# A change to a kernel

A Trainium2 kernel in raw Bass. Each change is traced through the code before it is run; then its result is given, and at the end why.

## The inputs

From the reference program:

~~~python
kernel_name = 'mk_macaron_d1_jaxref_r4_5c4b86'
~~~

The reference program's inputs, by name, type and shape:

~~~text
L0_attn_x: float32 [2, 2048, 256]
L0_attn_W_dq: float32 [256, 64]
L0_attn_W_uq: float32 [64, 256]
L0_attn_W_dkv: float32 [256, 64]
L0_attn_W_uk: float32 [64, 256]
L0_attn_W_uv: float32 [64, 256]
L0_attn_W_o: float32 [256, 256]
L0_ffn_wqkv: float32 [2, 256, 1536]
L0_ffn_q_scale: float32 [2, 64]
L0_ffn_k_scale: float32 [2, 64]
L0_ffn_wo: float32 [2, 512, 256]
L0_ffn_ln_g: float32 [2, 256]
L0_ffn_ln_b: float32 [2, 256]
L0_ffn_w1: float32 [2, 256, 1364]
L0_ffn_b1: float32 [2, 1364]
L0_ffn_w2: float32 [2, 682, 256]
L0_ffn_b2: float32 [2, 256]
~~~

## The kernel

This version passes the check below. Parts that the changes do not touch are left out, as marked.

~~~python
from contextlib import ExitStack
import numpy as np
import concourse.bass as bass
from concourse import mybir
F32 = mybir.dt.float32
BF16 = mybir.dt.bfloat16
ALU = mybir.AluOpType
ACT = mybir.ActivationFunctionType
AX = mybir.AxisListType
P = 128
B, N, D = 2, 2048, 256
KD = D // P
DEPTH = 2
LH, LD = 8, 64
# ... lines 15 to 23 left out
BLK = 512
NB = B * N // BLK
BPB = N // BLK
# ... lines 27 to 37 left out
WIDTH = N + 1
def local_attention_tables():
    half = np.arange(0, LD, 2, dtype=np.float32)
# ... lines 41 to 52 left out
def shape_constants():
    i, j = np.arange(P)[:, None], np.arange(P)[None, :]
    ident = (i == j).astype(np.float32)
# ... lines 56 to 58 left out
    before = np.where(i > j, NEG, 0.0)
# ... lines 60 to 65 left out
C_ID, C_MEAN, C_CQ, C_CK, C_LOCAL, C_FIRST, C_PICK = (k * P for k in (0, 1, 2, 3, 4, 6, 8))
NCONST = 9 * P
def macaron(nc, x, W_dq, W_uq, W_dkv, W_uk, W_uv, W_o, wqkv, q_scale, k_scale, wo, ln_g, ln_b, w1, b1, w2, b2,
            tables, constants, out, resid, stages=None):
    ds = bass.ds
    with ExitStack() as ctx:
        def sem(name):
            return ctx.enter_context(nc.semaphore(name))
        XA = ctx.enter_context(nc.sbuf_tensor("XA", [P, KD, B * WIDTH], F32))
        XB = ctx.enter_context(nc.sbuf_tensor("XB", [P, KD, B * WIDTH], F32))
        const = ctx.enter_context(nc.sbuf_tensor("const", [P, NCONST], F32))
# ... lines 77 to 80 left out
        banks = ctx.enter_context(nc.psum_tensor("banks", [P, 8, 512], F32))
# ... lines 82 to 85 left out
            def take(self, cols, dt=F32):
                words = cols if dt == F32 else (cols + 1) // 2
                ap = arena[:, self.at:self.at + words]
                self.at += words
                assert self.at <= SPACE, self.at
                return ap if dt == F32 else ap.bitcast(dt)
        ident = const[:, C_ID:C_ID + P]
        mean_w = const[:, C_MEAN:C_MEAN + P]
# ... lines 94 to 128 left out
        mlp.at = KD * 3 * INNER + INNER // P * D + KD * 2 * HID + NC * D + 2 * NC + 3 * KD + WPB * 4 * LD + 4 * LD
# ... lines 130 to 133 left out
        G = mlp.take(2 * BLK).rearrange("p (b n) -> p b n", b=2)
# ... lines 135 to 140 left out
        WO = [cau.take(D) for _ in range(2)]
# ... lines 142 to 151 left out
        VS = [cau.take(16 * HG * VW).rearrange("p (t h n) -> p t h n", t=16, h=HG) for _ in range(2)]
# ... lines 153 to 156 left out
        STG = cau.take(2 * 16 * P, BF16).rearrange("p (s g n) -> p s g n", s=2, g=16)
        MS = cau.take(4 * P, BF16).rearrange("p (r n) -> p r n", r=4)
        MT = cau.take(BLK, BF16)
        LVE = cau.take(4)
# ... lines 161 to 169 stand in the diff
        const_in = sem("const_in")
        carrier = sem("carrier")
# ... lines 172 to 181 stand in the diff
        mlp_w = sem("mlp_w")
        attn_end = sem("attn_end")
        mlp_end = sem("mlp_end")
        tab_ready = sem("tab_ready")
        l_mean = sem("l_mean")
        l_dev = sem("l_dev")
        l_sq = sem("l_sq")
        l_var = sem("l_var")
        l_ve = sem("l_ve")
        l_rs = sem("l_rs")
        l_rt = sem("l_rt")
        l_out = sem("l_out")
# ... lines 194 to 241 left out
        c_kept = sem("c_kept")
# ... lines 243 to 253 left out
        mt_in = sem("mt_in")
        st_ready = sem("st_ready")
        e_done = sem("e_done")
        pv_done = sem("pv_done")
        acc_kept = sem("acc_kept")
# ... lines 259 to 265 stand in the diff
        for half in range(2):
            plan += [("norm", 2 * half), ("layers", half), ("join", half)]
            if half == 0:
                plan += [("norm", 1), "causal"]
        plan += ["store"]
# ... lines 271 to 273 left out
        STEPS = [(qb, kt) for qb in range(4) for kt in range(4 * qb + 4)]
# ... lines 275 to 277 left out
        def slot_plan(kind):
            if kind == END:
                return [[("flip", 3, "before"), ("norm", 3, "before"), ("out", 3, 0, "before"), ("out", 3, 1, "before")]]
            early, late = [[] for _ in STEPS], [[] for _ in STEPS]
            for qb, end in enumerate(QB_ENDS):
# ... lines 283 to 287 left out
                early[end + 2].append(("flip", qb, which))
                late[end + 2].append(("norm", qb, which))
                late[end + 3].append(("out", qb, 0, which))
                early[end + 4].append(("out", qb, 1, which))
            if kind != LAST:
                for m in range(4):
                    for hf, t in enumerate(PROJECT_AT[m]):
                        late[t].append(("project", m, hf))
                    for i, t in enumerate(TURN_AT[m]):
                        (late if early[t] else early)[t].append(("turn", m, i // 2, i % 2))
# ... lines 298 to 378 left out
        def slots(eng, slot):
            slot(FIRST, 0, 0)
            with eng.Fori(0, (B * NG - 2) // 2) as i:
# ... lines 382 to 384 left out
        def wait_alone(eng, s, value):
            eng.wait_ge(s, value)
            eng.sem_inc(carrier, 1)
        def phases(eng, what, done=None):
            for n, ph in enumerate(plan):
                name, arg = ph if isinstance(ph, tuple) else (ph, None)
# ... lines 391 to 394 left out
                        what[name](n, arg)
                eng.drain().then_inc(phase_done, 1)
                eng.wait_ge(phase_done, ENGINES * (n + 1))
        def tok(t):
# ... lines 399 to 417 stand in the diff
                    lay = ds(l, 1)
                    sp.wait_ge(attn_end, FREE + p * 4)
                    sp.dma_start(wqkv_sb, wqkv[lay].rearrange("o (k p) n -> (o p) k n", p=P)).then_inc(attn_w, 16)
                    sp.dma_start(wo_sb, wo[lay].rearrange("o (k p) n -> (o p) k n", p=P)).then_inc(attn_w, 16)
                    sp.dma_start(tab, tables.rearrange("p w s d -> p (w s d)")).then_inc(attn_w, 16)
                    H = LD // 2
                    for s, g in ((0, q_scale), (2, k_scale)):
                        row = g[lay]
                        sp.dma_start(gains[:, s, :], row.to_broadcast([P, LD])).then_inc(attn_w, 16)
                        sp.dma_start(gains[:, s + 1, 0:H], row[:, H:LD].to_broadcast([P, H])).then_inc(attn_w, 16)
                        sp.dma_start(gains[:, s + 1, H:LD], row[:, 0:H].to_broadcast([P, H])).then_inc(attn_w, 16)
                    sp.wait_ge(mlp_end, FREE + p * 4)
# ... lines 430 to 432 left out
                        sp.dma_start(w2_sb[0:z, c, :], w2[lay, a:a + z, :].rearrange("o p n -> (o p) n")).then_inc(mlp_w, 16)
                        for s in range(2):
                            sp.dma_start(b1_sb[0:z, s, c:c + 1], b1[lay, s * HID + a:s * HID + a + z].rearrange("o p -> p o")).then_inc(mlp_w, 16)
                    for dst, src in ((b2_sb, b2), (g_sb, ln_g), (lb_sb, ln_b)):
# ... lines 437 to 444 stand in the diff
                sp.dma_start(WD[:, :, DC:2 * DC], W_dkv.rearrange("(k p) n -> p k n", p=P)).then_inc(c_w, 16)
                wb = WB.rearrange("p (g n) -> p g n", g=NG)
                sp.dma_start(wb[0:DC, :, 0:64], W_uq.rearrange("c (g n) -> c g n", g=NG)).then_inc(c_w, 16)
                sp.dma_start(wb[DC:P, :, 64:128], W_uk.rearrange("c (g n) -> c g n", g=NG)).then_inc(c_w, 16)
                sp.dma_start(wb[DC:P, :, 128:192], W_uv.rearrange("c (g n) -> c g n", g=NG)).then_inc(c_w, 16)
                wov = W_o.rearrange("(g h d) n -> g h d n", h=HG, d=CD)
                def prepare(kind, v, par):
                    for m in range(4):
                        sp.wait_ge(shared_kept, turn(kind, v, ("maxima", m)) + 1)
                        for h in range(HG):
                            sp.dma_start(QT[par][KS:KS + MROWS, h, m * BLK:(m + 1) * BLK], MT[KS:KS + MROWS, :]).then_inc(mt_in, 16)
                        if m == 0:
                            for h in range(HG):
                                sp.dma_start(WO[par][32 * h:32 * h + CD, :],
                                             wov[ds(v % NG, 1), h, :, :].rearrange("o d n -> (o d) n")).then_inc(wo_in, 16)
                def slot(kind, u, par):
                    if kind != LAST:
                        prepare(kind, u + 1, 1 - par)
                prepare(PROLOGUE, 0, 0)
# ... lines 464 to 475 stand in the diff
        def _(pe):
            def mm(*a, **k):
# ... lines 478 to 508 stand in the diff
                def project(t, r, first):
                    pe.wait_ge(h_staged, W(1, t, 1))
                    for c in range(3):
# ... lines 512 to 516 left out
                        for k in range(KD):
                            last = mm(banks[:, c, :], hT[:, r % 2, k, :], wqkv_sb[:, k, c * INNER:(c + 1) * INNER],
                                      start=(k == 0), stop=(k == 1))
                        last.then_inc(qkv_ready, 1)
                def turn_p(t, r, first):
                    for g in range(4):
# ... lines 523 to 527 left out
                        for h in (0, 1):
                            for s in (0, 1):
                                c = (2 * h + s) * P
                                last = nc.tensor.transpose(banks[:, P_BANK[g], c:c + P], S[:, 2 * g + h, s * P:(s + 1) * P], ident)
                        last.then_inc(p_turned, 1)
                def turn_qk(t, r, others):
                    pe.wait_ge(k_scaled, W(1, t, 1))
                    for s in range(2):
                        if others:
                            pe.wait_ge(pt_dve if s else pt_act, W(2, t - 1, 1))
                        for g in range(4):
                            last = nc.tensor.transpose(banks[:, 5 + s, g * P:(g + 1) * P],
                                                       QK[:, s * INNER + g * P:s * INNER + (g + 1) * P], ident)
# ... lines 541 to 584 left out
                def step(s, r, a, bc, de, t0=None):
                    if a:
                        project(s, r, t0 == 0)
                    if de:
                        turn_p(s - 2, (r + 2) % 4, t0 == 2)
                    if bc:
                        turn_qk(s - 1, (r + 3) % 4, de)
                    if de:
                        turn_r(s - 2)
                        values(s - 2, (r + 2) % 4, t0 == 2)
                    if bc:
                        scores(s - 1, (r + 3) % 4, t0 == 1, de)
                    if de:
                        project_out(s - 2, (r + 2) % 4)
# ... lines 599 to 608 left out
            def mlp_phase(p):
# ... lines 610 to 654 left out
                def step(n, first, ahead):
                    pe.wait_ge(m_hn, W(2, n, 2))
                    if ahead:
                        mean(n + 1, False)
                    up(n, 0, first)
                    up(n, 1, first)
                    if ahead:
                        var(n + 1, False)
                    up(n, 2, first)
                    up(n, 3, first)
                    if ahead:
                        turn(n + 1)
                    up(n, 4, first)
                    up(n, 5, first)
                    down(n, first)
# ... lines 670 to 686 left out
            def causal(n):
# ... lines 688 to 701 left out
                def item(kind, v, par, it):
                    what = it[0]
                    if what == "project":
                        _, m, hf = it
# ... lines 706 to 712 left out
                    elif what == "turn":
                        _, m, s, hh = it
# ... lines 715 to 723 left out
                    elif what == "chunk":
                        _, i, qb, r, kc, h = it
# ... lines 726 to 743 left out
                def tail(kind, u, par, it, at):
                    _, qb = it[0:2]
# ... lines 746 to 756 left out
                    else:
# ... lines 758 to 760 left out
                        mm(shared, WO[par][:, ch * P:(ch + 1) * P], ON, start=True, stop=True).then_inc(shared_full, 1)
                def scores(u, t, hp, par, first):
# ... lines 763 to 765 left out
                    if kt == 0 and hp == 0:
                        pe.wait_ge(mt_in, 16 * FREE + u * 256 + 64 * (qb + 1))
# ... lines 768 to 778 left out
                def values(u, t, par, first):
# ... lines 780 to 785 left out
                    for h in range(HG):
                        last = mm(banks[32 * h:32 * h + VW, 6, j * P:BLK], VS[par][:, kt, h, :], PR[:, t % 2, h, 0:w],
# ... lines 788 to 808 left out
                        item(PROLOGUE, 0, 0, it)
                slots(pe, slot)
                u = B * NG - 1
                values(u, len(STEPS) - 1, u % 2, False)
# ... lines 813 to 843 stand in the diff
                def step(s, r, a, bc, de, t0=None):
                    if a:
                        for c in range(2):
                            act.wait_ge(qkv_ready, W(3, s, c + 1))
                            if t0 != 0:
                                act.wait_ge(rot_done, W(4, s - 1, 2 * c + 2))
                            nc.scalar.activation(QR[:, c * INNER:(c + 1) * INNER], banks[:, c, :], ACT.Copy).then_inc(qk_raw, 1)
                    if de:
                        for i, g in enumerate((0, 2)):
                            act.wait_ge(p_turned, W(4, s - 2, g + 1))
                            nc.scalar.activation(PT[:, g, :], banks[:, P_BANK[g], :], ACT.Copy).then_inc(pt_act, 1)
                    if bc:
                        act.wait_ge(qk_turned, W(2, s - 1, 1))
                        b5 = banks[:, 5, :].rearrange("p (g n) -> p g n", g=4)
                        qz = Qz.rearrange("p (g e) n -> p g e n", e=2)
                        for e in range(2):
                            sl = slice(64 * e, 64 * e + 64)
                            nc.scalar.activation(qz[sl, :, e, :], b5[sl], ACT.Copy).then_inc(q_saved, 1)
                    if de:
                        act.wait_ge(r_ready, W(1, s - 2, 1))
                        if t0 != 2:
                            act.wait_ge(o_normed, W(1, s - 3, 1))
                        nc.scalar.activation(RT, banks[:, 3, :], ACT.Copy).then_inc(r_kept, 1)
                    if a:
                        if t0 != 0:
                            act.wait_ge(ss_done, W(2, s - 1, 1))
                        nc.scalar.activation(SQ.rearrange("p (b n) -> p b n", b=2), banks[:, 0:2, :], ACT.Square).then_inc(sq_done, 1)
                        act.wait_ge(qkv_ready, W(3, s, 3))
                        nc.scalar.activation(V[:, r, :], banks[:, 2, :], ACT.Copy).then_inc(v_saved, 1)
                    if bc:
                        act.wait_ge(negm, W(1, s - 1, 1))
                        rn = (r + 3) % 2
                        for h in range(LH):
                            nc.scalar.activation(S[:, h, :], S[:, h, :], ACT.Exp, bias=NMX[:, h:h + 1],
                                                 scale=RN[:, rn, h:h + 1], accum_out=SUM[:, h:h + 1]).then_inc(p_done, 1)
# ... lines 879 to 886 left out
            def mlp_phase(p):
                def W(k, n, i):
                    return (p * NB + n) * k + i
                def square(n):
                    act.wait_ge(m_dev, W(2, n, 2))
                    nc.scalar.activation(DSQ, DV, ACT.Square).then_inc(m_sq, 1)
# ... lines 893 to 906 left out
                def step(n, first, ahead):
                    if ahead:
                        square(n + 1)
                    for c in range(4):
                        gelu(n, c, first)
                    if ahead:
                        affine(n + 1)
                    gelu(n, 4, first)
                    gelu(n, 5, first)
# ... lines 916 to 922 left out
            def layers(n, half):
                with act.Fori(0, DEPTH) as l:
# ... lines 925 to 931 left out
                    act.drain().then_inc(mlp_end, 1)
                    act.wait_ge(mlp_end, FREE + p * 4 + 4)
            def causal(n):
                with act.Fori(0, NB // 2) as q:
                    for r in range(2):
                        act.wait_ge(c_lat, 2 * q + r + 1)
                        nc.scalar.activation(XA[:, 0, ds(col(2 * q + r) + 1, BLK)], banks[:, r, :], ACT.Copy).then_inc(c_kept, 1)
                nc.scalar.preload_act_table(ACT.Exp)
                def item(kind, v, par, it):
# ... lines 941 to 944 left out
                    if what == "project":
                        _, m, hf = it
# ... lines 947 to 949 left out
                        nc.scalar.activation(Hs[:, :, 2 * hf:2 * hf + 2, :].rearrange("p s r n -> p r s n"),
                                             qkv[:, :, 0:128].rearrange("p r (s n) -> p r s n", s=2), ACT.Copy).then_inc(c_hi, 1)
                        t0 = 4 * m + 2 * hf
                        nc.scalar.activation(VS[par][:, t0:t0 + 2, :, 0:CD],
                                             qkv[:, :, 128:192].rearrange("p r (h d) -> p r h d", d=CD), ACT.Copy).then_inc(c_v, 1)
                    elif what == "turn":
                        _, m, s, hh = it
                        dst = (QT, KTc)[s][par]
                        nc.scalar.activation(dst[0:KS, 2 * hh:2 * hh + 2, m * BLK:(m + 1) * BLK],
                                             banks16[0:KS, 7, :].rearrange("p (h n) -> p h n", h=2), ACT.Copy).then_inc(shared_kept, 1)
                    else:
                        act.wait_ge(mt_in, 16 * FREE + v * 256 + 64 * it[1])
                        nc.scalar.activation(MT[KS:KS + MROWS, :], banks16[KS:KS + MROWS, 7, 0:BLK], ACT.Copy).then_inc(shared_kept, 1)
# ... lines 963 to 970 left out
                def keep(u, t, first):
# ... lines 972 to 975 left out
                    nc.scalar.activation(AC, banks[:, 6, :], ACT.Copy).then_inc(acc_kept, 1)
# ... lines 977 to 995 left out
        def _(dve):
            tt = nc.vector.tensor_tensor
            cp = nc.vector.tensor_copy
            def load(n):
# ... lines 1000 to 1026 stand in the diff
                tab4 = tab.rearrange("p (w n) -> p w n", w=WPB)
                def rotate(t, r, c, first):
                    dve.wait_ge(qk_raw, W(2, t, c + 1))
                    if not first:
# ... lines 1031 to 1033 left out
                    cs = tab4[:, ds(w, 1), 2 * c * LD:(2 * c + 1) * LD].to_broadcast([P, LH, LD])
                    sn = tab[:, ds(w * (4 * LD) + (2 * c + 1) * LD, LD)]
                    sl = slice(c * INNER, (c + 1) * INNER)
                    tt(T1[:, sl].rearrange("p (h n) -> p h n", h=LH), raw.rearrange("p (h n) -> p h n", h=LH), cs, ALU.mult).then_inc(rot_done, 1)
                    tt(T2[:, sl].rearrange("p (h s n) -> p h s n", h=LH, s=2),
                       raw.rearrange("p (h s n) -> p h s n", h=LH, s=2)[:, :, ::-1, :],
                       sn.rearrange("p (s n) -> p s n", s=2).unsqueeze(1).to_broadcast([P, LH, 2, LD // 2]),
                       ALU.mult).then_inc(rot_done, 1)
                def step(s, r, a, bc, de, t0=None):
                    t2, t1 = s - 2, s - 1
                    if de:
# ... lines 1045 to 1049 left out
                        cp(RX.rearrange("p (h n) -> p h n", h=LH), RS.unsqueeze(2).to_broadcast([P, LH, LD])).then_inc(r_wide, 1)
                    if a:
                        rotate(s, r, 0, t0 == 0)
                    if de:
                        for g in (1, 3):
                            dve.wait_ge(p_turned, W(4, t2, g + 1))
                            cp(PT[:, g, :], banks[:, P_BANK[g], :]).then_inc(pt_dve, 1)
                    if bc:
                        dve.wait_ge(qk_turned, W(2, t1, 2))
                        cp(KT[:, (r + 3) % 2, :, :], banks[:, 6, :].rearrange("p (g n) -> p g n", g=4)).then_inc(k_saved, 1)
# ... lines 1060 to 1068 left out
                    if de:
                        dve.wait_ge(r_kept, W(1, t2, 1))
                        dve.wait_ge(o_ready, W(1, t2, 1))
                        tt(OT.rearrange("p k n -> p (k n)"), banks[:, 7, :], RT, ALU.mult).then_inc(o_normed, 1)
                    if bc:
                        if r == 1 and t0 is None:
                            off = C_FIRST - (C_FIRST - C_LOCAL) * ((t1 % WPB + WPB - 1) // WPB)
                            cp(MC, const[:, ds(off, 2 * P)]).then_inc(mask_set, 1)
                            dve.wait_ge(mask_set, p * (NT // 4 - 1) + t1 // 4)
                        for g in range(4):
                            wait_alone(dve, s_ready, W(4, t1, g + 1))
                            for h in (0, 1):
# ... lines 1081 to 1084 left out
                                nc.vector.tensor_tensor_reduce(
                                    out=S[:, hd, :], in0=banks[:, 3 + g % 2, h * 256:(h + 1) * 256], in1=mask, scale=1.0,
                                    scalar=-3e38, op0=ALU.add, op1=ALU.max, accum_out=MX[:, hd:hd + 1]).then_inc(s_max, 1)
                        dve.wait_ge(s_max, W(8, t1, 8))
                        dve.wait_ge(rn_done, W(1, t1, 1))
                        nc.vector.scalar_tensor_tensor(out=NMX, in0=MX, scalar=-1.0, in1=RN[:, (r + 3) % 2, 0:8],
                                                       op0=ALU.mult, op1=ALU.mult).then_inc(negm, 1)
# ... lines 1092 to 1097 left out
                tt(tab.rearrange("p (w n) -> p w n", w=WPB), tab.rearrange("p (w n) -> p w n", w=WPB),
                   gains.rearrange("p s d -> p (s d)").unsqueeze(1).to_broadcast([P, WPB, 4 * LD]), ALU.mult).then_inc(tab_ready, 1)
# ... lines 1100 to 1108 left out
            def mlp_phase(p):
                def W(k, n, i):
                    return (p * NB + n) * k + i
                def dev(n):
                    dve.wait_ge(m_mean, W(1, n, 1))
                    for k in range(KD):
                        tt(DV[:, k, :], XB[:, k, ds(col(n) + 1 - k, BLK)], banks[:, 0, :], ALU.subtract).then_inc(m_dev, 1)
                def ve(n):
                    dve.wait_ge(m_var, W(1, n, 1))
                    nc.vector.tensor_scalar(VE.unsqueeze(2), banks[:, 1, 0:384].rearrange("p (r n) -> p r n", r=4)[:, :, 0:1], 1e-5, None,
                                            ALU.add).then_inc(m_ve, 1)
                def hn0(n, first):
# ... lines 1121 to 1124 left out
                    tt(HN0, DV, banks[:, 0:1, :].to_broadcast([P, KD, BLK]), ALU.mult).then_inc(m_hn0, 1)
                def gate(n, c, first):
# ... lines 1127 to 1131 left out
                    nc.vector.scalar_tensor_tensor(out=AG[0:z, c, :], in0=banks[0:z, 2 + c % 2, :], scalar=b1_sb[0:z, 0, c:c + 1],
                                                   in1=G[0:z, c % 2, :], op0=ALU.add, op1=ALU.mult).then_inc(ag_done, 1)
                def add(n):
                    for ch in range(KD):
                        dve.wait_ge(w2_ready, W(2, n, ch + 1))
                        c = ds(col(n) + 1, BLK)
                        nc.vector.scalar_tensor_tensor(out=XA[:, ch, c], in0=banks[:, 6 + ch, :], scalar=b2_sb[:, ch:ch + 1],
                                                       in1=XB[:, ch, c], op0=ALU.add, op1=ALU.add).then_inc(y_added, 1)
                def step(n, first, ahead):
                    if ahead:
                        dev(n + 1)
                    gate(n, 0, first)
                    gate(n, 1, first)
                    if ahead:
                        ve(n + 1)
                    gate(n, 2, first)
                    gate(n, 3, first)
                    if ahead:
                        hn0(n + 1, False)
                    gate(n, 4, first)
                    gate(n, 5, first)
                    add(n)
                dve.wait_ge(mlp_w, (p + 1) * 16 * (1 + 3 * NC + 6))
                dev(0)
                ve(0)
                hn0(0, True)
                step(0, True, True)
                with dve.Fori(1, NB - 1) as n:
# ... lines 1160 to 1165 stand in the diff
                    dve.drain().then_inc(attn_end, 1)
                    dve.wait_ge(attn_end, FREE + p * 4 + 4)
                    mlp_phase(p)
# ... lines 1169 to 1178 stand in the diff
                    last = cp(KTc[par][KS:KS + MROWS, :, :],
                              const[KS:KS + MROWS, C_PICK:C_PICK + HG].unsqueeze(2).to_broadcast([MROWS, HG, N]))
                last.then_inc(c_init, 1)
                stg = STG.rearrange("p s g (k d) -> p s g k d", d=CD)
# ... lines 1183 to 1186 left out
                def item(kind, v, par, it):
                    what = it[0]
                    if what == "project":
                        _, m, hf = it
                        rr = slice(2 * hf, 2 * hf + 2)
                        dve.wait_ge(c_v, v * 8 + (2 * m + hf + 1))
                        tt(R1[:, :, rr, :].rearrange("p s r n -> p r s n"), qk,
                           Hs[:, :, rr, :].rearrange("p s r n -> p r s n"), ALU.subtract).then_inc(shared_kept, 1)
                        if hf == 1:
                            dve.wait_ge(shared_kept, turn(kind, v, it) + 1)
                            cp(Ms.rearrange("p s r n -> p (s r n)"), R1.rearrange("p s r n -> p (s r n)")).then_inc(c_mid, 1)
# ... lines 1198 to 1200 left out
                            cp(stg[:, 0, :, 0:3, :], hv[:, 0].unsqueeze(2).to_broadcast([P, 16, 3, CD])).then_inc(c_placed, 1)
                            dve.wait_ge(c_mid, v * 4 + (m + 1))
                            tt(Ls.rearrange("p s r n -> p (s r n)"), R1.rearrange("p s r n -> p (s r n)"),
                               Ms.rearrange("p s r n -> p (s r n)"), ALU.subtract).then_inc(c_lo, 1)
                            cp(stg[:, 1, :, 0:4:3, :], hv[:, 1].unsqueeze(2).to_broadcast([P, 16, 2, CD])).then_inc(c_placed, 1)
                            cp(stg[:, 1, :, 5, :], hv[:, 1]).then_inc(c_placed, 1)
                            cp(stg[:, 0, :, 3:5, :], mv[:, 0].unsqueeze(2).to_broadcast([P, 16, 2, CD])).then_inc(c_placed, 1)
                            cp(stg[:, 1, :, 1:5:3, :], mv[:, 1].unsqueeze(2).to_broadcast([P, 16, 2, CD])).then_inc(c_placed, 1)
                            dve.wait_ge(c_lo, v * 4 + (m + 1))
                            cp(stg[:, 0, :, 5, :], lv[:, 0]).then_inc(c_placed, 1)
                            cp(stg[:, 1, :, 2, :], lv[:, 1]).then_inc(c_placed, 1)
                    elif what == "chunk":
                        _, i, qb, r, kc, h = it
# ... lines 1214 to 1216 left out
                    elif what == "split":
# ... lines 1218 to 1224 left out
                        cp(part[0], nm).then_inc(m_chain, 1)
                        dve.wait_ge(m_chain, v * 20 + (5 * qb + 2))
                        tt(n1, nm, part[0], ALU.subtract).then_inc(m_chain, 1)
                        dve.wait_ge(m_chain, v * 20 + (5 * qb + 3))
                        cp(part[1], n1).then_inc(m_chain, 1)
                        dve.wait_ge(m_chain, v * 20 + (5 * qb + 4))
                        tt(part[2], n1, part[1], ALU.subtract).then_inc(m_chain, 1)
                def tail(u, it, at):
                    qb = it[1]
                    dve.wait_ge(shared_full, at + 1)
                    if it[0] == "flip":
# ... lines 1236 to 1238 left out
                        cp(RC.rearrange("p (g n) -> p g n", n=VW), RS16.unsqueeze(2).to_broadcast([P, 16, VW])).then_inc(c_wide, 1)
                    elif it[0] == "norm":
                        tt(ON, AC, banks[:, 7, :], ALU.mult).then_inc(on_done, 1)
                        dve.wait_ge(on_done, u * 4 + qb + 1)
                        dve.sem_inc(shared_kept, 1)
                    else:
                        ch = it[2]
                        c = ds((u // NG) * WIDTH + 1 + qb * BLK, BLK)
                        tt(XB[:, ch, c], banks[:, 7, :], XB[:, ch, c], ALU.add).then_inc(shared_kept, 1)
# ... lines 1248 to 1262 left out
        def _(pool):
            gt = nc.gpsimd.tensor_tensor
            cp = nc.gpsimd.tensor_copy
            def load(n):
                for s in START_FREE:
                    pool.sem_inc(s, FREE)
                for s in START_FREE_DMA:
                    pool.sem_inc(s, 16 * FREE)
                for X in (XA, XB):
                    for b in range(B):
# ... lines 1273 to 1286 stand in the diff
                def stage(t, r, far):
                    if far:
                        wait_alone(pool, qkv_ready, W(3, t - 2, 3))
                    for k in range(KD):
                        last = cp(hT[:, r % 2, k, :], XA[:, k, ds(tok(t) + 1 - k, P)])
                    last.then_inc(h_staged, 1)
                def step(s, r, a, bc, de, t0=None):
                    if a and (t0 is None or t0 + 1 < NT):
                        stage(s + 1, (r + 1) % 4, t0 is None or t0 >= 1)
                    if a:
                        pool.wait_ge(rot_done, W(4, s, 4))
                        if t0 != 0:
                            pool.wait_ge(qk_turned, W(2, s - 1, 2))
                        gt(QK, T1, T2, ALU.add).then_inc(qk_sum, 1)
                        pool.wait_ge(ss_done, W(2, s, 2))
                        if de:
                            pool.wait_ge(p_done, W(8, s - 2, 8))
                        gt(RN[:, r % 2, :], SSc, half_neg[:, :], ALU.pow).then_inc(rn_done, 1)
                        pool.wait_ge(rn_done, W(1, s, 1))
                        pool.wait_ge(qk_sum, W(1, s, 1))
                        kk = QK[:, INNER:2 * INNER].rearrange("p (h n) -> p h n", h=LH)
                        gt(kk, kk, RN[:, r % 2, 8:16].unsqueeze(2).to_broadcast([P, LH, LD]), ALU.mult).then_inc(k_scaled, 1)
# ... lines 1309 to 1312 left out
                for s in range(4):
                    step(s, s, True, s >= 1, s >= 2, s)
                with pool.Fori(1, NT // 4 - 1) as q4:
                    i = 4 * q4
                    for r in range(4):
                        step(i + r, r, True, True, True)
                for s in range(NT - 4, NT):
                    step(s, s % 4, True, True, True, s)
                step(NT, 0, False, True, True)
                step(NT + 1, 1, False, False, True)
            def mlp_phase(p):
                def rsqrt(n):
                    pool.wait_ge(m_ve, p * NB + n + 1)
# ... lines 1326 to 1328 left out
            def layers(n, half):
                with pool.Fori(0, DEPTH) as l:
                    p = l + DEPTH * half
                    local(p)
                    pool.drain().then_inc(attn_end, 1)
                    wait_alone(pool, attn_end, FREE + p * 4 + 4)
                    mlp_phase(p)
                    pool.drain().then_inc(mlp_end, 1)
                    pool.wait_ge(mlp_end, FREE + p * 4 + 4)
            def causal(n):
# ... lines 1339 to 1349 left out
                pool.wait_ge(c_kept, FREE + NB)
# ... lines 1351 to 1362 left out
def kernel(**inputs):
# ... lines 1364 to 1375 left out
    resid = nc.dram_tensor("resid", (P, KD, B * WIDTH), F32, kind="Internal").ap()
# ... lines 1377 to 1379 left out
~~~

## The check

Each version is built for the chip and then run in the instruction-level simulator with its race detector on. The run must end, and the outputs must be finite and agree with the reference within bounds. A version can fail by a data race, a semaphore race, a deadlock, NaN or inf, wrong values, a read of memory that it has not written, or a refusal by the build. The simulator fills memory that was never written with NaN and refuses most reads of bytes that still belong to an earlier tile. The race detector takes semaphore waits and drains, with what follows from them, as order. Queue order serves between TensorE's matmuls and transposes, except in the row-tile case below; on another engine it does not order a compute instruction's write after an earlier compute instruction's read, whatever the distance. It also counts as data races, when nothing orders them, two engines on one PSUM bank and 32-partition quadrant, reads included; two matmuls from different row tiles of one tiling mode into one bank and quadrant; and two Pool instructions in which different Q7 cores both read or both write the same 16 partitions, the cores being counted from each operand's start partition. A wait on an engine's compute instruction covers its earlier compute instructions. Most reads of SBUF or PSUM bytes last written under another tensor's name are refused, padding included.

## Change 1, to the kernel above

~~~diff
--- before.py
+++ after.py
@@ -161,9 +161,9 @@
         LRS = cau.take(4)
         blocks = Cut()
         blocks.at = cau.at
-        XIN = blocks.take(4 * D).rearrange("p (r n) -> p r n", r=4)
-        LNV = blocks.take(KD * BLK).rearrange("p (k n) -> p k n", k=KD)
-        LNS = blocks.take(KD * BLK).rearrange("p (k n) -> p k n", k=KD)
+        XIN = [blocks.take(4 * D).rearrange("p (r n) -> p r n", r=4) for _ in range(2)]
+        LNV = [blocks.take(KD * BLK).rearrange("p (k n) -> p k n", k=KD) for _ in range(2)]
+        LNS = [blocks.take(KD * BLK).rearrange("p (k n) -> p k n", k=KD) for _ in range(2)]
         QT = [cau.take(HG * N, BF16).rearrange("p (h n) -> p h n", h=HG) for _ in range(2)]
         KTc = [cau.take(HG * N, BF16).rearrange("p (h n) -> p h n", h=HG) for _ in range(2)]
         phase_done = sem("phase_done")
@@ -172,10 +172,14 @@
         setup = sem("setup")
         x_in = sem("x_in")
         x_turned = sem("x_turned")
-        x_kept = sem("x_kept")
+        x_kept_act = sem("x_kept_act")
+        x_kept_dve = sem("x_kept_dve")
         resid_moved = sem("resid_moved")
+        resid_back = sem("resid_back")
+        joined = sem("joined")
         y_turned = sem("y_turned")
-        y_kept = sem("y_kept")
+        y_kept_act = sem("y_kept_act")
+        y_kept_dve = sem("y_kept_dve")
         y_out = sem("y_out")
         ystage = sem("ystage")
         attn_w = sem("attn_w")
@@ -259,7 +263,7 @@
         c_wide = sem("c_wide")
         on_done = sem("on_done")
         FREE = 1
-        START_FREE = [x_turned, x_kept, y_kept, y_turned, attn_end, mlp_end, l_out, c_kept]
+        START_FREE = [x_turned, x_kept_act, x_kept_dve, y_kept_act, y_kept_dve, y_turned, attn_end, mlp_end, l_out, c_kept]
         START_FREE_DMA = [y_out, mt_in]
         block = ctx.enter_context(nc.Block())
         plan = ["load"]
@@ -399,19 +403,28 @@
             return t * P + t // WPB
         def col(n):
             return n * BLK + n // BPB
+        def skewed(eng, step):
+            for j in range(2):
+                step(j, j)
+            with eng.Fori(1, NB // 2) as h:
+                for r in range(2):
+                    step(2 * h + r, r)
+            for j in range(NB, NB + 2):
+                step(j, j % 2)
         P_BANK = (5, 6, 3, 4)
         @block.sync
         def _(sp):
             def load(n):
                 sp.dma_start(const[:, :], constants).then_inc(const_in, 16)
                 xr = x.rearrange("b (m r p) d -> (b m) p r d", r=4, p=P)
-                with sp.Fori(0, NB) as i:
-                    sp.wait_ge(x_turned, FREE + i * 1)
-                    sp.dma_start(XIN, xr[ds(i, 1), :, :, :].rearrange("o p r d -> (o p) r d")).then_inc(x_in, 16)
-                sp.wait_ge(x_kept, FREE + 2 * NB)
+                with sp.Fori(0, NB // 2) as h:
+                    for r in range(2):
+                        sp.wait_ge(x_turned, FREE + 2 * h)
+                        sp.dma_start(XIN[r], xr[ds(2 * h + r, 1), :, :, :].rearrange("o p r d -> (o p) r d")).then_inc(x_in, 16)
+                sp.wait_ge(x_kept_act, FREE + NB)
+                sp.wait_ge(x_kept_dve, FREE + NB)
                 sp.wait_ge(setup, 3)
                 sp.dma_start(resid, XB[:, :, :]).then_inc(resid_moved, 16)
-                sp.wait_ge(resid_moved, 16)
             def layers(n, half):
                 with sp.Fori(0, DEPTH) as l:
                     p = l + DEPTH * half
@@ -437,8 +450,9 @@
                         for k in range(KD):
                             sp.dma_start(dst[:, k:k + 1], src[lay, k * P:(k + 1) * P].rearrange("o p -> p o")).then_inc(mlp_w, 16)
             def join(n, half):
-                sp.dma_start(XB[:, :, :], resid).then_inc(resid_moved, 16)
-                sp.wait_ge(resid_moved, 16 * (2 + 2 * half))
+                for i in range(NB):
+                    c = slice(i * BLK + i // BPB, (i + 1) * BLK + i // BPB + 1)
+                    sp.dma_start(XB[:, :, c], resid[:, :, c]).then_inc(resid_back, 16)
             def causal(n):
                 sp.wait_ge(c_init, 4)
                 sp.dma_start(WD[:, :, 0:DC], W_dq.rearrange("(k p) n -> p k n", p=P)).then_inc(c_w, 16)
@@ -464,12 +478,13 @@
                 slots(sp, slot)
                 sp.wait_ge(shared_kept, ALL_TURNS)
                 sp.dma_start(resid, XB[:, :, :]).then_inc(resid_moved, 16)
-                sp.wait_ge(resid_moved, 16 * 3)
             def store(n):
                 yr = out.rearrange("b (m r p) d -> (b m) p r d", r=4, p=P)
-                with sp.Fori(0, NB) as i:
-                    sp.wait_ge(y_kept, FREE + 2 * i + 2)
-                    sp.dma_start(yr[ds(i, 1), :, :, :].rearrange("o p r d -> (o p) r d"), XIN).then_inc(y_out, 16)
+                with sp.Fori(0, NB // 2) as h:
+                    for r in range(2):
+                        sp.wait_ge(y_kept_act, FREE + 2 * h + (r + 1))
+                        sp.wait_ge(y_kept_dve, FREE + 2 * h + (r + 1))
+                        sp.dma_start(yr[ds(2 * h + r, 1), :, :, :].rearrange("o p r d -> (o p) r d"), XIN[r]).then_inc(y_out, 16)
                 sp.wait_ge(y_out, 16 * FREE + 16 * NB)
             phases(sp, dict(load=load, layers=layers, join=join, causal=causal, store=store))
         @block.tensor
@@ -478,31 +493,42 @@
                 return nc.tensor.matmul(*a, **k)
             def load(n):
                 pe.wait_ge(const_in, 16)
-                with pe.Fori(0, NB) as i:
-                    pe.wait_ge(x_in, 16 * i + 16)
-                    pe.wait_ge(x_kept, FREE + 2 * i)
-                    for k in range(KD):
-                        for r in range(4):
-                            last = nc.tensor.transpose(banks[:, k, r * P:(r + 1) * P], XIN[:, r, k * P:(k + 1) * P], ident)
-                    last.then_inc(x_turned, 1)
+                with pe.Fori(0, NB // 2) as h:
+                    for b in range(2):
+                        pe.wait_ge(x_in, 32 * h + 16 * b + 16)
+                        pe.wait_ge(x_kept_act, FREE + 2 * h)
+                        pe.wait_ge(x_kept_dve, FREE + 2 * h)
+                        for k in range(KD):
+                            for r in range(4):
+                                last = nc.tensor.transpose(banks[:, 2 * b + k, r * P:(r + 1) * P], XIN[b][:, r, k * P:(k + 1) * P], ident)
+                        last.then_inc(x_turned, 1)
             def norm(n, q):
-                with pe.Fori(0, NB) as i:
-                    j = i + q * NB
-                    for k in range(KD):
-                        if k == 0:
-                            pe.wait_ge(l_out, FREE + j)
-                        last = mm(banks[:, 0, :], mean_w, XB[:, k, ds(col(i) + 1, BLK)], start=(k == 0), stop=(k == 1))
-                    last.then_inc(l_mean, 1)
-                    pe.wait_ge(l_sq, j + 1)
-                    for r in range(4):
+                G = q * NB
+                def step(j, r):
+                    early, late = isinstance(j, int) and j < 2, isinstance(j, int) and j >= NB
+                    if not early:
+                        pe.wait_ge(l_rs, j + (G - 1))
+                        if not (isinstance(j, int) and j + G < 3):
+                            pe.wait_ge(l_out, FREE + j + (G - 2))
+                        for k in range(4):
+                            last = nc.tensor.transpose(banks[:, 2, k * P:(k + 1) * P], LRS[:, k:k + 1].to_broadcast([P, P]), ident)
+                        last.then_inc(l_rt, 1)
+                    if not late:
+                        if not (isinstance(j, int) and j + G == 0):
+                            pe.wait_ge(l_dev, 2 * j + 2 * G)
                         for k in range(KD):
-                            last = mm(banks[:, 1, r * 96:(r + 1) * 96], LNS[:, k, r * P:(r + 1) * P], mean_w[:, 0:96],
-                                      start=(k == 0), stop=(k == 1))
-                    last.then_inc(l_var, 1)
-                    pe.wait_ge(l_rs, j + 1)
-                    for r in range(4):
-                        last = nc.tensor.transpose(banks[:, 2, r * P:(r + 1) * P], LRS[:, r:r + 1].to_broadcast([P, P]), ident)
-                    last.then_inc(l_rt, 1)
+                            last = mm(banks[:, 0, :], mean_w, XB[:, k, ds(col(j) + 1, BLK)], start=(k == 0), stop=(k == 1))
+                        last.then_inc(l_mean, 1)
+                    if not (isinstance(j, int) and j in (0, NB + 1)):
+                        pe.wait_ge(l_sq, j + G)
+                        if not (isinstance(j, int) and j + G == 1):
+                            pe.wait_ge(l_ve, j + (G - 1))
+                        for t in range(4):
+                            for k in range(KD):
+                                last = mm(banks[:, 1, t * 96:(t + 1) * 96], LNS[(r + 1) % 2][:, k, t * P:(t + 1) * P], mean_w[:, 0:96],
+                                          start=(k == 0), stop=(k == 1))
+                        last.then_inc(l_var, 1)
+                skewed(pe, step)
             def local(p):
                 def W(k, t, i):
                     return (p * NT + t) * k + i
@@ -813,31 +839,41 @@
                 for it in PLANS[END][0]:
                     tail(END, u, u % 2, it, turn(END, u + 1, it))
             def store(n):
-                with pe.Fori(0, NB) as i:
-                    pe.wait_ge(ystage, i + 1)
-                    pe.wait_ge(y_kept, FREE + 2 * i)
-                    for k in range(KD):
-                        for r in range(4):
-                            last = nc.tensor.transpose(banks[:, r // 2, (r % 2) * D + k * P:(r % 2) * D + (k + 1) * P],
-                                                       LNV[:, k, r * P:(r + 1) * P], ident)
-                    last.then_inc(y_turned, 1)
+                with pe.Fori(0, NB // 2) as h:
+                    for b in range(2):
+                        pe.wait_ge(ystage, 2 * h + b + 1)
+                        pe.wait_ge(y_kept_act, FREE + 2 * h)
+                        pe.wait_ge(y_kept_dve, FREE + 2 * h)
+                        for k in range(KD):
+                            for r in range(4):
+                                last = nc.tensor.transpose(banks[:, 2 * b + r // 2, (r % 2) * D + k * P:(r % 2) * D + (k + 1) * P],
+                                                           LNV[b][:, k, r * P:(r + 1) * P], ident)
+                        last.then_inc(y_turned, 1)
             phases(pe, dict(load=load, norm=norm, layers=layers, causal=causal, store=store))
         @block.scalar
         def _(act):
             def load(n):
-                with act.Fori(0, NB) as i:
-                    act.wait_ge(x_turned, FREE + i + 1)
-                    nc.scalar.activation(XB[:, 1, ds(col(i) + 1, BLK)], banks[:, 1, :], ACT.Copy).then_inc(x_kept, 1)
+                with act.Fori(0, NB // 2) as h:
+                    for b in range(2):
+                        act.wait_ge(x_turned, FREE + 2 * h + b + 1)
+                        nc.scalar.activation(XB[:, 1, ds(col(2 * h + b) + 1, BLK)], banks[:, 2 * b + 1, :], ACT.Copy).then_inc(x_kept_act, 1)
             def store(n):
-                with act.Fori(0, NB) as i:
-                    act.wait_ge(y_turned, FREE + i + 1)
-                    act.wait_ge(y_out, 16 * FREE + 16 * i)
-                    nc.scalar.activation(XIN[:, 2:4, :], banks[:, 1, :].rearrange("p (r n) -> p r n", r=2), ACT.Copy).then_inc(y_kept, 1)
+                with act.Fori(0, NB // 2) as h:
+                    for b in range(2):
+                        act.wait_ge(y_turned, FREE + 2 * h + b + 1)
+                        act.wait_ge(y_out, 16 * FREE + 32 * h)
+                        nc.scalar.activation(XIN[b][:, 2:4, :], banks[:, 2 * b + 1, :].rearrange("p (r n) -> p r n", r=2),
+                                             ACT.Copy).then_inc(y_kept_act, 1)
             def norm(n, q):
-                with act.Fori(0, NB) as i:
-                    j = i + q * NB
-                    act.wait_ge(l_dev, 2 * j + 2)
-                    nc.scalar.activation(LNS, LNV, ACT.Square).then_inc(l_sq, 1)
+                G = q * NB
+                def step(j, r):
+                    if isinstance(j, int) and j >= NB:
+                        return
+                    act.wait_ge(l_dev, 2 * j + (2 * G + 2))
+                    if not (isinstance(j, int) and j + G < 2):
+                        act.wait_ge(l_var, j + (G - 1))
+                    nc.scalar.activation(LNS[r], LNV[r], ACT.Square).then_inc(l_sq, 1)
+                skewed(act, step)
             def local(p):
                 def W(k, t, i):
                     return (p * NT + t) * k + i
@@ -1000,27 +1036,36 @@
                 dve.wait_ge(const_in, 16)
                 cp(maskb[:, 0, :], ident).then_inc(setup, 1)
                 cp(maskb[:, 1:3, :], const[:, C_CQ:C_CQ + 2 * P].rearrange("p (a n) -> p a n", a=2)).then_inc(setup, 1)
-                with dve.Fori(0, NB) as i:
-                    dve.wait_ge(x_turned, FREE + i + 1)
-                    cp(XB[:, 0, ds(col(i) + 1, BLK)], banks[:, 0, :]).then_inc(x_kept, 1)
+                with dve.Fori(0, NB // 2) as h:
+                    for b in range(2):
+                        dve.wait_ge(x_turned, FREE + 2 * h + b + 1)
+                        cp(XB[:, 0, ds(col(2 * h + b) + 1, BLK)], banks[:, 2 * b, :]).then_inc(x_kept_dve, 1)
             def store(n):
-                with dve.Fori(0, NB) as i:
-                    dve.wait_ge(y_turned, FREE + i + 1)
-                    dve.wait_ge(y_out, 16 * FREE + 16 * i)
-                    cp(XIN[:, 0:2, :], banks[:, 0, :].rearrange("p (r n) -> p r n", r=2)).then_inc(y_kept, 1)
+                with dve.Fori(0, NB // 2) as h:
+                    for b in range(2):
+                        dve.wait_ge(y_turned, FREE + 2 * h + b + 1)
+                        dve.wait_ge(y_out, 16 * FREE + 32 * h)
+                        cp(XIN[b][:, 0:2, :], banks[:, 2 * b, :].rearrange("p (r n) -> p r n", r=2)).then_inc(y_kept_dve, 1)
             def norm(n, q):
-                with dve.Fori(0, NB) as i:
-                    j = i + q * NB
-                    c = ds(col(i) + 1, BLK)
-                    dve.wait_ge(l_mean, j + 1)
-                    for k in range(KD):
-                        tt(LNV[:, k, :], XB[:, k, c], banks[:, 0, :], ALU.subtract).then_inc(l_dev, 1)
-                    dve.wait_ge(l_var, j + 1)
-                    nc.vector.tensor_scalar(LVE.unsqueeze(2), banks[:, 1, 0:384].rearrange("p (r n) -> p r n", r=4)[:, :, 0:1], 1e-5, None,
-                                            ALU.add).then_inc(l_ve, 1)
-                    dve.wait_ge(l_rt, j + 1)
-                    dve.wait_ge(l_dev, 2 * j + 2)
-                    tt(XA[:, :, c], LNV, banks[:, 2:3, :].to_broadcast([P, KD, BLK]), ALU.mult).then_inc(l_out, 1)
+                G = q * NB
+                def step(j, r):
+                    early, late = isinstance(j, int) and j < 2, isinstance(j, int) and j >= NB
+                    if not early:
+                        dve.wait_ge(l_rt, j + (G - 1))
+                        dve.wait_ge(l_dev, 2 * j + (2 * G - 2))
+                        tt(XA[:, :, ds(col(j - 2) + 1, BLK)], LNV[r], banks[:, 2:3, :].to_broadcast([P, KD, BLK]), ALU.mult)\
+                            .then_inc(l_out, 1)
+                    if not late:
+                        dve.wait_ge(l_mean, j + (G + 1))
+                        for k in range(KD):
+                            tt(LNV[r][:, k, :], XB[:, k, ds(col(j) + 1, BLK)], banks[:, 0, :], ALU.subtract).then_inc(l_dev, 1)
+                    if not (isinstance(j, int) and j in (0, NB + 1)):
+                        dve.wait_ge(l_var, j + G)
+                        if not (isinstance(j, int) and j + G == 1):
+                            dve.wait_ge(l_rs, j + (G - 1))
+                        nc.vector.tensor_scalar(LVE.unsqueeze(2), banks[:, 1, 0:384].rearrange("p (r n) -> p r n", r=4)[:, :, 0:1],
+                                                1e-5, None, ALU.add).then_inc(l_ve, 1)
+                skewed(dve, step)
             def local(p):
                 def W(k, t, i):
                     return (p * NT + t) * k + i
@@ -1160,6 +1205,7 @@
                     step(n, False, True)
                 step(NB - 1, False, False)
             def layers(n, half):
+                dve.wait_ge(resid_moved, 16 * (half + 1))
                 with dve.Fori(0, DEPTH) as l:
                     p = l + DEPTH * half
                     local(p)
@@ -1169,10 +1215,13 @@
                     dve.drain().then_inc(mlp_end, 1)
                     dve.wait_ge(mlp_end, FREE + p * 4 + 4)
             def join(n, half):
-                dve.wait_ge(resid_moved, 16 * (2 + 2 * half))
-                for k in range(KD):
-                    nc.vector.scalar_tensor_tensor(out=XB[:, k, :], in0=XA[:, k, :], scalar=0.5, in1=XB[:, k, :],
-                                                   op0=ALU.mult, op1=ALU.add)
+                for i in range(NB):
+                    c = slice(i * BLK + i // BPB, (i + 1) * BLK + i // BPB + 1)
+                    dve.wait_ge(resid_back, 16 * (NB * half + i + 1))
+                    if i:
+                        dve.wait_ge(joined, NB * half + i)
+                    nc.vector.scalar_tensor_tensor(out=XB[:, :, c], in0=XA[:, :, c], scalar=0.5, in1=XB[:, :, c],
+                                                   op0=ALU.mult, op1=ALU.add).then_inc(joined, 1)
             def causal(n):
                 dve.wait_ge(c_init, 3)
                 for par in range(2):
@@ -1273,14 +1322,20 @@
                         last = nc.gpsimd.memset(X[:, :, b * WIDTH:b * WIDTH + 1], 0.0)
                 nc.gpsimd.memset(half_neg[:, :], -0.5).then_inc(setup, 1)
             def norm(n, q):
-                with pool.Fori(0, NB) as i:
-                    j = i + q * NB
-                    pool.wait_ge(l_ve, j + 1)
+                G = q * NB
+                def step(j):
+                    pool.wait_ge(l_ve, j + (G + 1))
+                    if not (isinstance(j, int) and j + G == 0):
+                        wait_alone(pool, l_rt, j + G)
                     gt(LRS, LVE, half_neg[:, 0:4], ALU.pow).then_inc(l_rs, 1)
+                step(0)
+                with pool.Fori(1, NB) as j:
+                    step(j)
             def store(n):
-                with pool.Fori(0, NB) as i:
-                    pool.wait_ge(y_turned, FREE + i)
-                    cp(LNV, XB[:, :, ds(col(i) + 1, BLK)]).then_inc(ystage, 1)
+                with pool.Fori(0, NB // 2) as h:
+                    for b in range(2):
+                        pool.wait_ge(y_turned, FREE + 2 * h)
+                        cp(LNV[b], XB[:, :, ds(col(2 * h + b) + 1, BLK)]).then_inc(ystage, 1)
             def local(p):
                 def W(k, t, i):
                     return (p * NT + t) * k + i
~~~

### Trace

1. Hunks in order.
- Arena: `XIN`, `LNV`, `LNS` become pairs.
- Semaphores: `x_kept` and `y_kept` split by engine; `resid_back` and `joined` added; `START_FREE` follows.
- `skewed` added: steps 0, 1, a loop 2..7, then 8, 9.
- sync load: two input DMAs per trip on `x_in`; the wait on the `resid` save is gone. join: eight slice DMAs on `resid_back`. causal: last wait gone. store: two output DMAs per trip.
- PE load and store use banks 0 to 3; norm is skewed over banks 0, 1, 2.
- ACT load, store and norm follow the pairs.
- DVE load, store and norm follow; layers gains a `resid_moved` wait; join goes slice by slice.
- Pool norm waits `l_rt`; store is paired.

2. Space. `blocks` takes 2*(1024+1024+1024) = 6144 words from `cau.at`, where `QT` and `KTc` also begin. HG comes from an omitted line. `P` partitions and `WO[par][32 * h...]` with `W_uq` columns of 64 suggest 4 heads, so `QT` plus `KTc` would take 16384 words, already inside the arena. Phases separate the uses. No space problem is seen.

3. Load, trip h=0. SP waits `x_turned >= 1` twice and issues both DMAs. PE waits `x_in >= 16`, then 32. Can DMA 1 help meet the 16? Both are in flight on one semaphore. The Trainium skill's DMA page says completion is not FIFO per issuing engine, and that two in-flight DMAs sharing a semaphore can satisfy an early wait before the first has landed. So the 16 does not prove that `XIN[0]` has landed. This stands as a semaphore race candidate; how strictly the detector treats one queue is not printed. The before version had a single DMA in flight here.

4. Load, banks. At h=1 PE waits both kept semaphores for 1+2, which covers blocks 0 and 1, so banks 0 to 3 are free. SP at h=1 waits `x_turned >= 3`, so both `XIN` are read. For b=1 of trip 0, ACT reads bank 1 while PE writes banks 2 and 3: different banks. The waits close this.

5. The `resid` save. `layers` on DVE waits `resid_moved >= 16*(half+1)`: 16 for the load save, 32 for the causal save, matching the two remaining increments. Norm between them only reads XB. join(0) comes after the DVE wait and a phase barrier, and causal's save comes after DVE has waited for all `resid_back`. Writers of XB in `local` other than DVE, if any, are in omitted lines.

6. Norm on PE, G=0, j=2. It waits `l_rs >= 1`, transposes LRS into bank 2, and increments `l_rt` to 1. Mean 2 waits `l_dev >= 4`, so bank 0 has been read. Var of block 1 waits `l_sq >= 2` and `l_ve >= 1`, so bank 1 was read. At j=3, `l_out >= 1+1` covers block 0's output reading bank 2. At j=8 and 9 only the transpose and (at 8) var run. The bank guards hold.

7. Norm on ACT. Square 2 waits `l_dev >= 6` and `l_var >= 1`, so `LNS[0]` was read by var 0. Fine.

8. Norm on Pool. Block j waits `l_ve >= j+1` and `l_rt >= j`, so LRS was transposed before being overwritten. DVE's next LVE write waits `l_rs >= j-1` at step j for block j-1, so Pool's read of block j-2 is done. Both close. Deadlock check: PE's rt 0 at step 2 needs rs 0, which needs ve 0 at DVE step 1, which needs var 0 at PE step 1. No cycle there.

9. Norm on DVE, j=2, r=0. Order: wait `l_rt >= 1`, wait `l_dev >= 2`, `tt(XA..., LNV[r], ...)` reads `LNV[0]`, wait `l_mean >= 3`, then `tt(LNV[r][:, k, :], ...)` writes `LNV[0]`. What orders the write after the read? Only `l_mean >= 3` lies between them. Mean 2 on PE follows `l_rs >= 1` and `l_dev >= 4`; at j+G=2 its `l_out` wait asks for 1, which `FREE` alone meets. None of these needs output 0, whose increment raises `l_out` to 2. At j=5, r=1: PE waits `l_out >= 1+3`, covering outputs 0 to 2, while the read in question is output 3. So it is always one short. The check says that queue order on this engine does not order a write after an earlier read. The before version had PE wait `l_out >= FREE + j` ahead of mean j, which covered this. The new order leaves an unordered read and write of `LNV[r]` on all trips from j=2 to 7: a data race.

10. join, slices. `c = slice(i*BLK + i//BPB, (i+1)*BLK + i//BPB + 1)`: i=0 gives columns 0 to 512, i=1 gives 512 to 1024, i=3 gives 1536 to 2048, i=4 gives 2049 to 2561. Neighbours within a batch share a column. DMA 0 and DMA 1 both write XB column 512 with no wait between them. DVE's slice 0 reads and writes column 512 after `resid_back >= 16` only, while DMA 1 may still be writing it. This is a second data race. `joined` orders the DVE instructions alone; if DMA 1 lands first, column 512 receives half of XA twice, so the value is wrong as well.

11. join's counts. `resid_back >= 16*(i+1)` with eight DMAs in flight is the same ambiguity as step 3.

12. Store. ACT and DVE wait `y_out >= 16 + 32h`, the sum of all outputs issued before trip h; those of trip h need these very copies first, so no ambiguity. Pool rewrites `LNV` after `y_turned >= 1+2h`. PE's banks at trip h wait for both kept semaphores. This part holds.

13. Legality. `XB[:, :, c]` in `scalar_tensor_tensor` is a plain SBUF pattern with an immediate scalar; the transposes and copies keep their former forms. No refusal by the build is seen.

14. Weighing. The `LNV[r]` read and overwrite on DVE occurs in the first norm phase on every schedule, and the overlapping join slices add DMA against DMA and DMA against DVE on column 512. The shared `x_in` count occurs earlier and could be reported as a semaphore race, but whether the detector separates DMAs of one queue is less certain. It would also leave the PE read of `XIN[0]` unordered. The forecast is a data race, with a semaphore race as the main alternative.

Verdict before the run: it fails with a data race (chance of passing: 3 in 100).

### Result

The version failed with a semaphore race.

~~~text
SemaphoreRace: PE (I-20523) waits for semaphore $104 x_in >= 16, which can be met by SP (I-67) (incremented it to 16) and also by SP (I-73) (incremented it to 32): on hardware the wait may pass after either.
~~~

## Trying a fix

Step 3 found this fault: the message's `x_in >= 16` on PE can be met by either SP load, I-67 or I-73. The repair tried here uses one count per `XIN` slot. Step 11's `resid_back` has the same slip; the hazards of steps 9 and 10 are mended too.

~~~diff
--- before.py
+++ after.py
@@ -171,10 +171,10 @@
         carrier = sem("carrier")
         setup = sem("setup")
-        x_in = sem("x_in")
+        x_in = [sem("x_in_%d" % r) for r in range(2)]
         x_turned = sem("x_turned")
         x_kept_act = sem("x_kept_act")
         x_kept_dve = sem("x_kept_dve")
         resid_moved = sem("resid_moved")
-        resid_back = sem("resid_back")
+        resid_back = [sem("resid_back_%d" % i) for i in range(NB)]
         joined = sem("joined")
         y_turned = sem("y_turned")
@@ -421,5 +421,5 @@
                     for r in range(2):
                         sp.wait_ge(x_turned, FREE + 2 * h)
-                        sp.dma_start(XIN[r], xr[ds(2 * h + r, 1), :, :, :].rearrange("o p r d -> (o p) r d")).then_inc(x_in, 16)
+                        sp.dma_start(XIN[r], xr[ds(2 * h + r, 1), :, :, :].rearrange("o p r d -> (o p) r d")).then_inc(x_in[r], 16)
                 sp.wait_ge(x_kept_act, FREE + NB)
                 sp.wait_ge(x_kept_dve, FREE + NB)
@@ -452,6 +452,6 @@
             def join(n, half):
                 for i in range(NB):
-                    c = slice(i * BLK + i // BPB, (i + 1) * BLK + i // BPB + 1)
-                    sp.dma_start(XB[:, :, c], resid[:, :, c]).then_inc(resid_back, 16)
+                    c = slice(i * BLK + i // BPB + (1 if i % BPB else 0), (i + 1) * BLK + i // BPB + 1)
+                    sp.dma_start(XB[:, :, c], resid[:, :, c]).then_inc(resid_back[i], 16)
             def causal(n):
                 sp.wait_ge(c_init, 4)
@@ -496,5 +496,5 @@
                 with pe.Fori(0, NB // 2) as h:
                     for b in range(2):
-                        pe.wait_ge(x_in, 32 * h + 16 * b + 16)
+                        pe.wait_ge(x_in[b], 16 * h + 16)
                         pe.wait_ge(x_kept_act, FREE + 2 * h)
                         pe.wait_ge(x_kept_dve, FREE + 2 * h)
@@ -1058,4 +1058,6 @@
                     if not late:
                         dve.wait_ge(l_mean, j + (G + 1))
+                        if not early:
+                            dve.wait_ge(l_out, FREE + j + (G - 1))
                         for k in range(KD):
                             tt(LNV[r][:, k, :], XB[:, k, ds(col(j) + 1, BLK)], banks[:, 0, :], ALU.subtract).then_inc(l_dev, 1)
@@ -1217,6 +1219,6 @@
             def join(n, half):
                 for i in range(NB):
-                    c = slice(i * BLK + i // BPB, (i + 1) * BLK + i // BPB + 1)
-                    dve.wait_ge(resid_back, 16 * (NB * half + i + 1))
+                    c = slice(i * BLK + i // BPB + (1 if i % BPB else 0), (i + 1) * BLK + i // BPB + 1)
+                    dve.wait_ge(resid_back[i], 16 * (half + 1))
                     if i:
                         dve.wait_ge(joined, NB * half + i)
~~~

Each `x_in[b]` has one load in flight, and each `resid_back[i]` one DMA per join. The `l_out` wait at step j counts outputs through block j-2, so `LNV[r]` is free; it waits only on earlier DVE work. The join slices now meet without a shared column and still cover the zero columns. Eight more semaphores net seem to fit. The main risk is an `XB` writer in the left-out part of `local` that is not ordered after the `resid` save. Chance of passing: 82 in 100.

The patched version passed the check.

The pass confirms the patched version as a whole on the simulator; it was not run on a chip. The patch cures the fault and keeps two loads in flight, giving up only back-to-back DVE output and overwrite of `LNV[r]`. The `LNV` and join hunks were not tested alone. "It waits only on earlier DVE work" is not exact: `l_out` is in `START_FREE`, so Pool's `FREE` counts too. The `local` risk was a guess at left-out lines.

## Why change 1 failed

The rule that decides the case is the one in the message, and the Trainium skill's DMA page gives its ground: a DMA's 16 is the sum of its engines' separate completions, so two DMAs in flight on one semaphore can fill an early count together. Before the change `sp.wait_ge(x_turned, FREE + i * 1)` held each load until the previous block was transposed.

A chip would be harmed too: PE could transpose an `XIN[0]` that has partly not landed. The DMA page reports stale partitions from this pattern.

The trace in hindsight. Step 3 reached the cause with the right numbers. Step 14 ranked it wrongly: it called it "less certain" "whether the detector separates DMAs of one queue" and put the norm race first. The check lists a semaphore race as a failure of its own. `plan = ["load"]` puts this wait before any norm.

The faults of steps 9, 10 and 11 hold on recount, though no run shows them. Step 9: at j=5 with G=0, PE has waited for `l_out` 4, outputs 0 to 2, while DVE overwrites what output 3 reads; the patched version's added wait is for 5 there. Step 10: slices 0 and 1 shared column 512, and slice 1 now starts at 513. Step 11: each slice now has its own `resid_back[i]`.

Step 12 gives a reason that is false for b=1: the output of `XIN[0]` in trip h needs only the b=0 copies, so it may be in flight at the b=1 waits on `y_out`. Its conclusion stands. Each engine has already waited for the same count ahead of its b=0 copy, so that output's increments come after all the increments that the b=1 wait counts.

To carry over. When a change puts a second DMA in flight, check whether both increment one semaphore and whether any wait asks for less than their full sum. Such a wait is safe only if each increment that it does not count is ordered after the wait, or after the increments that it does count. Rank an unsafe one by its phase, ahead of faults in later phases.
